# A change to a kernel

A Trainium2 kernel in Tile for eight cores. Each change is traced through the code before it is run; then its result is given, and at the end why.

## The inputs

From the reference program:

~~~python
kernel_name = 'mk_perceiver_d1_seqx_r2_eb7e4a'
~~~

The reference program's inputs, by name, type and shape, before any split over the cores:

~~~text
x: bfloat16 [8, 64, 512]
ctx_1024: bfloat16 [8, 1601, 512]
L0_xattn_Wq: bfloat16 [512, 512]
L0_xattn_bq: bfloat16 [512]
L0_xattn_Wkv: bfloat16 [512, 1024]
L0_xattn_bkv: bfloat16 [1024]
L0_xattn_Wproj: bfloat16 [512, 512]
L0_xattn_bproj: bfloat16 [512]
L0_attn_WQ: bfloat16 [16, 512, 64]
L0_attn_WK: bfloat16 [16, 512, 64]
L0_attn_WV_down: bfloat16 [16, 512, 64]
L0_attn_WV_up: bfloat16 [16, 64, 512]
L0_ffn_Wg: bfloat16 [512, 8]
L0_ffn_bg: bfloat16 [8]
L0_ffn_W1: bfloat16 [8, 512, 2048]
L0_ffn_b1: bfloat16 [8, 2048]
L0_ffn_W2: bfloat16 [8, 2048, 512]
L0_ffn_b2: bfloat16 [8, 512]
~~~

## The kernel

This version passes the check below.

~~~python
from concourse import mybir
import concourse.bass as bass
BF = mybir.dt.bfloat16
F32 = mybir.dt.float32
I32 = mybir.dt.int32
ALU = mybir.AluOpType
ACT = mybir.ActivationFunctionType
AX = mybir.AxisListType
GROUPS = [list(range(8))]
RANKS = ("core_a", "core_b", "hbm")
FMIN = -3.4028234663852886e38
LN_EXP_SET = 6
CAP = 256
DEN_LO, DEN_HI = 1e-30, 1e35
def input_shard_spec():
    return {
        "x": (RANKS, None, None),
        "ctx_1024": (RANKS, None, None),
        "L0_ffn_W1": (RANKS, None, None),
        "L0_ffn_W2": (RANKS, None, None),
        "L0_ffn_b1": (RANKS, None),
        "L0_ffn_b2": (RANKS, None),
    }
def kernel(tc, ins, outs):
    nc = tc.nc
    V, S, G, T, SP = nc.vector, nc.scalar, nc.gpsimd, nc.tensor, nc.sync
    KG = [(1536, 1, 65), (0, 4, 128), (512, 4, 128), (1024, 4, 128)]
    with (
        tc.tile_pool(name="one", bufs=1) as one,
        tc.tile_pool(name="work", bufs=2) as work,
        tc.tile_pool(name="ps_a", bufs=3, space=bass.MemoryType.PSUM) as psa,
        tc.tile_pool(name="ps_b", bufs=2, space=bass.MemoryType.PSUM) as psb,
        tc.tile_pool(name="ps_c", bufs=2, space=bass.MemoryType.PSUM) as psc,
        tc.tile_pool(name="ps_d", bufs=1, space=bass.MemoryType.PSUM) as psd,
    ):
        def sb(name, shape, dt=BF, tag=None):
            return one.tile(shape, dt, name=name, tag=tag or name)
        def wk_(name, shape, dt=BF):
            return work.tile(shape, dt, name=name, bufs=2 if name == "cT" else 1)
        def pa(shape, dt=F32):
            return psa.tile(shape, dt, name="pa")
        def pb(shape, dt=F32):
            return psb.tile(shape, dt, name="pb")
        def pc(shape, dt=F32):
            return psc.tile(shape, dt, name="pc")
        def after(a, b):
            tc.add_manual_dep(a.ins, b.ins.name, mybir.DependencyInfo(mybir.DependencyClass.NoSync, mybir.DependencyReason.DATA), reason="order")
        def row(ap):
            return ap.rearrange("(o c) -> o c", o=1)
        S.add_instruction(mybir.InstLoadActFuncSet(name=nc.get_next_instruction_name(), act_func_set_id=LN_EXP_SET, engine=mybir.EngineType.Activation, ins=[], outs=[]))
        av = psd.tile([128, 512], F32, name="av")
        line = [None]
        def kept(inst):
            if line[0] is not None:
                if line[0] is not True:
                    after(inst, line[0])
                line[0] = inst
        def mm(*args, **kw):
            kept(T.matmul(*args, **kw))
        def flp(*args):
            kept(T.transpose(*args))
        def keep_busy(n, to, rhs):
            for _ in range(n):
                mm(to[:, 0:rhs.shape[1]], wz[:], rhs, start=True, stop=True, skip_group_check=True)
        ctx = ins["ctx_1024"][0]
        Wkv = ins["L0_xattn_Wkv"].rearrange("(k p) c -> p k c", p=128)
        ctx_sb = [sb(f"ctx{g}", [kw, nt, 512]) for g, (_, nt, kw) in enumerate(KG)]
        def load_ctx(g):
            r0, nt, kw = KG[g]
            SP.dma_start(out=ctx_sb[g][:], in_=ctx[r0:r0 + nt * kw, :].rearrange("(p t) d -> p t d", t=nt))
        wk = sb("wk", [128, 4, 512])
        wv = sb("wv", [128, 4, 512])
        wq = sb("wq", [128, 4, 512])
        bqT = sb("bqT", [128, 4])
        x_sb = sb("x_sb", [64, 512])
        bpj = sb("bpj", [64, 512])
        load_ctx(0)
        for h in range(2):
            SP.dma_start(out=ctx_sb[1][:, 2 * h:2 * h + 2, :], in_=ctx[0:512, :].rearrange("(p t) d -> p t d", t=4)[:, 2 * h:2 * h + 2, :])
        SP.dma_start(out=x_sb[:], in_=ins["x"][0])
        for h in range(2):
            SP.dma_start(out=wk[:, :, 256 * h:256 * h + 256], in_=Wkv[:, :, 256 * h:256 * h + 256])
        SP.dma_start(out=wq[:], in_=ins["L0_xattn_Wq"].rearrange("(k p) c -> p k c", p=128))
        SP.dma_start(out=bqT[:], in_=ins["L0_xattn_bq"].rearrange("(m p) -> p m", p=128))
        SP.dma_start(out=wv[:], in_=Wkv[:, :, 512:1024])
        load_ctx(2)
        load_ctx(3)
        wp = sb("wp", [128, 4, 512])
        SP.dma_start(out=wp[:], in_=ins["L0_xattn_Wproj"].rearrange("(k p) c -> p k c", p=128))
        SP.dma_start(out=bpj[:], in_=row(ins["L0_xattn_bproj"]).to_broadcast([64, 512]))
        bvT = sb("bvT", [128, 4])
        SP.dma_start(out=bvT[:], in_=ins["L0_xattn_bkv"][512:1024].rearrange("(k p) -> p k", p=128))
        def headw(name, key):
            t = one.tile([128, 4, 16, 64], BF, name=name, tag=name)
            for k in range(4):
                SP.dma_start(out=t[:, k], in_=ins[key].rearrange("n (k p) d -> k p n d", k=4)[k])
            return t
        wU = sb("wU", [128, 8, 512])
        SP.dma_start(out=wU[:], in_=ins["L0_attn_WV_up"].rearrange("(q h) d e -> (h d) q e", h=2))
        wK = headw("wK", "L0_attn_WK")
        wQ = headw("wQ", "L0_attn_WQ")
        wD = headw("wD", "L0_attn_WV_down")
        wg = sb("wg", [128, 4, 8])
        SP.dma_start(out=wg[:], in_=ins["L0_ffn_Wg"].rearrange("(k p) e -> p k e", k=4))
        bg = sb("bg", [64, 8])
        SP.dma_start(out=bg[:], in_=row(ins["L0_ffn_bg"]).to_broadcast([64, 8]))
        w1 = sb("w1", [128, 4, 2048])
        SP.dma_start(out=w1[:], in_=ins["L0_ffn_W1"][0].rearrange("(k p) h -> p k h", k=4))
        b1 = sb("b1", [128, 16])
        SP.dma_start(out=b1[:], in_=ins["L0_ffn_b1"][0].rearrange("(p k) -> p k", k=16))
        b2 = sb("b2", [128, 512])
        SP.dma_start(out=b2[:], in_=ins["L0_ffn_b2"][0:1, :].to_broadcast([128, 512]))
        w2 = sb("w2", [128, 16, 512])
        SP.dma_start(out=w2[:], in_=ins["L0_ffn_W2"][0].rearrange("(p k) c -> p k c", k=16))
        wz = sb("wz", [128, 128])
        V.memset(wz[:], 0.0)
        ident = sb("ident", [128, 128])
        G.memset(ident[:], 0.0)
        G.affine_select(out=ident[:], in_=ident[:], compare_op=ALU.not_equal, fill=1.0, base=0, pattern=[[-1, 128]], channel_multiplier=1)
        qT = sb("qT", [128, 4, 64])
        eps = sb("eps", [128, 1], F32)
        G.memset(eps[:], 1e-5)
        va = []
        for g, (_, nt, kw) in enumerate(KG):
            t = sb(f"va{g}", [kw, nt, 16, 33])
            G.memset(t[:, :, :, 32:33], 1.0)
            va.append(t)
        def ln_stats(src, n, tag, behind_of):
            st = sb(tag + "_st", [n, 6], F32)
            after(V.bn_stats(out=st[:], in_=src), behind_of)
            mv = sb(tag + "_mv", [n, 2], F32)
            V.bn_aggr(out=mv[:], in_=st[:])
            return mv
        def rsqrt(out, src, bias=0.0):
            n = src.shape[0]
            S.activation(out, src, ACT.Ln, bias=eps[0:n])
            S.activation(out, out, ACT.Exp, scale=-0.5, bias=bias)
        xn1T = sb("xn1T", [128, 4, 64])
        def q_in():
            xps = pb([128, 4, 64], BF)
            for k in range(4):
                flp(xps[:, k, :], xn1[:, k * 128:(k + 1) * 128], ident[0:64, 0:64])
            V.tensor_copy(xn1T[:], xps[:])
        def q_proj():
            qps = pb([128, 4, 64])
            for m in range(4):
                for k in range(4):
                    mm(qps[:, m, :], wq[:, k, m * 128:(m + 1) * 128], xn1T[:, k, :], start=(m == 0 and k == 0), stop=(k == 3), skip_group_check=True)
            V.tensor_tensor(out=qT[:], in0=qps[:], in1=bqT[:].unsqueeze(2).to_broadcast([128, 4, 64]), op=ALU.add)
        scale = 32 ** -0.5
        kT = [sb(f"kT{g}", [128, 4, nt * kw]) for g, (_, nt, kw) in enumerate(KG)]
        marks = {}
        behind = []
        def scores(u, negmax=None):
            kw = KG[u[0][0]][2]
            n = len(u)
            pt = work.tile([128, 2, 1024], BF, name="pt", bufs=2)
            bank = [(pb, pc)[i // 2]([128, 2, 256]) for i in range(4)]
            for j, (g, t) in enumerate(u):
                for m in range(4):
                    for i in range(4):
                        hs = slice(32 * i, 32 * i + 32)
                        mm(bank[i][0:kw, j, m * 64:(m + 1) * 64], kT[g][hs, m, t * kw:(t + 1) * kw], qT[hs, m, :],
                                 start=(j == 0 and m == 0), stop=True, skip_group_check=True)
            for i in range(4):
                if negmax is not None:
                    sel, mT = negmax
                    for j in range(n):
                        for m in range(4):
                            mm(bank[i][0:kw, j, m * 64:(m + 1) * 64], sel[:, 2 * m + i // 2, 0:kw], mT[:, (i % 2) * 64:(i % 2) * 64 + 64], start=False, stop=True, skip_group_check=True)
                marks["act"] = S.activation(pt[0:kw, 0:n, i * 256:(i + 1) * 256], bank[i][0:kw, 0:n, :], ACT.Exp, scale=scale)
            return pt
        def attend(u, j, pt, first, last):
            g, t = u[j]
            kw = KG[g][2]
            for a in range(2):
                for i in range(4):
                    p = 4 * a + i
                    for h in range(2):
                        m = 2 * a + h
                        mm(av[64 * h:64 * h + 64, p * 33:p * 33 + 33], pt[0:kw, j, i * 256 + m * 64:i * 256 + m * 64 + 64], va[g][0:kw, t, 4 * m + i, :],
                           start=(first and p == 0), stop=last, skip_group_check=True)
        UNITS = [[(0, 0)]] + [[(g, t), (g, t + 1)] for g in (1, 2, 3) for t in (0, 2)]
        cTs = {}
        def flip(g, t, pool=pa, cp=V.tensor_copy):
            kw = KG[g][2]
            if g not in cTs:
                cTs[g] = wk_("cT", [128, 4, 4, 128])
            ps = pool([128, 4, 128], BF)
            for k in range(4):
                flp(ps[:, k, 0:kw], ctx_sb[g][:, t, k * 128:(k + 1) * 128], ident[0:kw, 0:kw])
            return cp(cTs[g][:, :, t, 0:kw], ps[:, :, 0:kw])
        def keys(g, between={}, pools=(pa, pa, pa, pa)):
            _, nt, kw = KG[g]
            n = nt * kw
            for m in range(4):
                between.get(m, lambda: None)()
                ps = pools[m]([128, 512])
                for k in range(4):
                    rhs = cTs[g][:, k, :, :].rearrange("p t c -> p (t c)")[:, 0:n]
                    mm(ps[:, 0:n], wk[:, k, m * 128:(m + 1) * 128], rhs, start=(k == 0), stop=(k == 3))
                (V.tensor_copy if m % 2 == 0 else S.copy)(kT[g][:, m, :], ps[:, 0:n])
        def values(g, t):
            kw = KG[g][2]
            ps = pa([128, 512])
            if (g, t) == UNITS[-1][-1]:
                for h, cp in enumerate((V.tensor_copy, S.copy)):
                    if h:
                        ps = pa([128, 256])
                    for k in range(4):
                        mm(ps[0:kw, 0:256], cTs[g][:, k, t, 0:kw], wv[:, k, 256 * h:256 * h + 256], start=(k == 0), stop=(k == 3))
                    cp(va[g][:, t, 8 * h:8 * h + 8, 0:32], ps[0:kw, 0:256].rearrange("p (h d) -> p h d", d=32))
                return
            for k in range(4):
                mm(ps[0:kw, :], cTs[g][:, k, t, 0:kw], wv[:, k, :], start=(k == 0), stop=(k == 3))
            marks["dve"] = V.tensor_copy(va[g][:, t, :, 0:32], ps[0:kw].rearrange("p (h d) -> p h d", d=32))
        line[0] = True
        keep_busy(22, av, wz[:])
        flip(0, 0)
        for t in range(4):
            flipped = flip(1, t, (pb, pc)[t // 2], (S.copy, V.tensor_copy)[t % 2])
        mv1 = ln_stats(x_sb[:], 64, "ln1", flipped)
        r1 = sb("r1", [64, 1], F32)
        rsqrt(r1[:], mv1[:, 1:2])
        xn1 = sb("xn1", [64, 512])
        V.tensor_scalar(out=xn1[:], in0=x_sb[:], scalar1=mv1[:, 0:1], scalar2=r1[:], op0=ALU.subtract, op1=ALU.mult)
        keys(1, {1: lambda: keys(0, {}, (pc, pc, pb, pb)), 2: q_in, 3: q_proj})
        def unit(n, last):
            u = UNITS[n]
            pt = scores(u)
            if n > 1:
                for j in range(len(UNITS[n - 1])):
                    attend(UNITS[n - 1], j, last, False, False)
            ahead = u[0][0] in (1, 2)
            final = ahead and u[-1][1] == 3
            for j, (g, t) in enumerate(u):
                if ahead and not (final and j):
                    flip(g + 1, t)
                    if final:
                        flip(g + 1, 3)
                values(g, t)
                if n == 1 and j == 0:
                    attend(UNITS[0], 0, last, True, False)
                if final and j == 0:
                    keys(g + 1)
            behind.append(dict(marks, pe=line[0]))
            return pt
        pt = None
        for n in range(len(UNITS) - 1):
            pt = unit(n, pt)
        ln8 = sb("ln8", [128, 1], F32)
        G.memset(ln8[:], -2.0794415416798357)
        identf = sb("identf", [128, 128], F32)
        G.tensor_copy(identf[:], ident[:])
        mean1 = sb("mean1", [128, 128])
        G.memset(mean1[:], 1.0 / 512)
        blk = sb("blk", [128, 128])
        G.memset(blk[:], 0.0)
        G.memset(blk[0:64, 0:64], 1.0)
        G.memset(blk[64:128, 64:128], 1.0)
        eye = sb("eye", [128, 64])
        maskT = sb("maskT", [128, 8, 64])
        G.memset(eye[:], 0.0)
        G.memset(maskT[:], 0.0)
        for h in range(2):
            hs = slice(64 * h, 64 * h + 64)
            G.affine_select(out=eye[hs], in_=eye[hs], compare_op=ALU.not_equal, fill=1.0, base=0, pattern=[[1, 64]], channel_multiplier=-1)
            G.affine_select(out=maskT[hs], in_=maskT[hs], compare_op=ALU.is_ge, fill=-1e30, base=0, pattern=[[0, 8], [-1, 64]], channel_multiplier=1)
        qk = sb("qk", [128, 8, 128])
        G.memset(qk[:], 0.0)
        iota8 = sb("iota8", [128, 8], F32)
        G.iota(iota8[:], pattern=[[1, 8]], base=0, channel_multiplier=0, allow_small_or_imprecise_dtypes=True)
        iotaC = sb("iotaC", [128, CAP])
        G.iota(iotaC[:], pattern=[[1, CAP]], base=1, channel_multiplier=0, allow_small_or_imprecise_dtypes=True)
        upto = sb("upto", [128, 128])
        G.memset(upto[:], 1.0)
        G.affine_select(out=upto[:], in_=upto[:], compare_op=ALU.is_ge, fill=0.0, base=0, pattern=[[1, 128]], channel_multiplier=-1)
        onesb = sb("onesb", [128, 128])
        G.memset(onesb[:], 1.0)
        pid = nc.gpsimd.partition_id()
        own = sb("own", [128, 4, 128])
        G.memset(own[:], 0.0)
        ido = ident[0:64, 0:64].rearrange("p (t q) -> p t q", t=4)
        G.tensor_copy(own[0:64, :, bass.ds(pid * 16, 16)], ido)
        pidf = sb("pidf", [128, 1], F32)
        G.tensor_copy(pidf[:], iota8[:, bass.ds(pid, 1)])
        def centre(w, n, tag, units, by=1.0):
            rm = sb(tag + "_rm", [128, n], F32)
            rmb = sb(tag + "_rmb", [128, n])
            for k in range(n):
                jk = wk_("cjunk", [128, 512])
                after(S.activation(jk[:], w[:, k, :], ACT.Identity, accum_out=rm[:, k:k + 1]), behind[units[k]]["act"])
            after(V.tensor_scalar(out=rm[:], in0=rm[:], scalar1=1.0 / 512, scalar2=None, op0=ALU.mult), behind[units[-1]]["dve"])
            V.tensor_scalar(out=rmb[:], in0=rm[:], scalar1=by, scalar2=None, op0=ALU.mult)
            for k in range(n):
                if by == 1.0:
                    V.tensor_scalar(out=w[:, k, :], in0=w[:, k, :], scalar1=rm[:, k:k + 1], scalar2=None, op0=ALU.subtract)
                else:
                    after(V.tensor_scalar(out=w[:, k, :], in0=w[:, k, :], scalar1=rm[:, k:k + 1], scalar2=by, op0=ALU.subtract, op1=ALU.mult), behind[4 + k // 4]["dve"])
            return w, rmb
        wpc, wpm = centre(wp, 4, "wp", [0, 0, 1, 1])
        wUc, wUm = centre(wU, 8, "wU", [1, 2, 2, 2, 3, 3, 4, 4], 1.0 / 16)
        xb = sb("xb", [64, 512], F32)
        G.tensor_tensor(out=xb[:], in0=x_sb[:], in1=bpj[:], op=ALU.add)
        mvb = ln_stats(xb[:], 64, "xb", behind[3]["dve"])
        V.tensor_scalar(out=xb[:], in0=xb[:], scalar1=mvb[:, 0:1], scalar2=None, op0=ALU.subtract)
        bw = pa([128, 8])
        for m in range(4):
            for k in range(4):
                mm(bw[:, m:m + 1], wpc[:, k, m * 128:(m + 1) * 128], bvT[:, k:k + 1], start=(m == 0 and k == 0), stop=True, skip_group_check=True)
        bws = sb("bws", [128, 4], F32)
        V.tensor_copy(bws[:], bw[:, 0:4])
        xrp = pa([128, 4, 64])
        for m in range(4):
            flp(xrp[:, m, :], xb[:, m * 128:(m + 1) * 128], identf[0:64, 0:64])
        xrT = sb("xrT", [128, 4, 64], F32)
        V.tensor_tensor(out=xrT[:], in0=xrp[:], in1=bws[:].unsqueeze(2).to_broadcast([128, 4, 64]), op=ALU.add)
        pt = unit(len(UNITS) - 1, pt)
        for j in range(2):
            attend(UNITS[-1], j, pt, False, j == 1)
        B4 = [128, 4, 64]
        B8 = [128, 8, 64]
        rec = sb("rec", [128, 8], F32)
        aoT = sb("aoT", [128, 2, 128])
        x1T = sb("x1T", B4, F32)
        x2T = sb("x2T", B4, F32)
        x2c = sb("x2c", [64, 512], F32)
        pay = sb("pay", [64, 280], F32)
        vd = sb("vd", B8)
        x1b = sb("x1b", B4)
        x2b = sb("x2b", B4)
        def bc(ap, n):
            return ap.unsqueeze(1).to_broadcast([ap.shape[0], n, ap.shape[1]])
        def cross_out(busy=None):
            ao = wk_("ao", [128, 8, 32])
            avv = av[:, 0:264].rearrange("p (g c) -> p g c", c=33)
            V.reciprocal(rec[:], avv[:, :, 32])
            for b in range(2):
                ps = slice(4 * b, 4 * b + 4)
                V.tensor_tensor(out=ao[:, ps], in0=avv[:, ps, 0:32], in1=rec[:, ps].unsqueeze(2).to_broadcast([128, 4, 32]), op=ALU.mult)
            if busy:
                busy(BUSY[0], wz[:])
            for b in range(2):
                aops = pa([128, 128], BF)
                flp(aops[:], ao[:, 4 * b:4 * b + 4, :].rearrange("p q d -> p (q d)"), ident[:])
                (V.tensor_copy, S.copy)[b](aoT[:, b, :], aops[:])
            if busy:
                busy(BUSY[1], wz[:])
            prj = pb(B4)
            for i in range(4):
                for m in range(4):
                    mm(prj[:, m, :], wpc[:, i, m * 128:(m + 1) * 128], aoT[:, i // 2, 64 * (i % 2):64 * (i % 2) + 64],
                       start=(i == 0 and m == 0), stop=(i == 3), skip_group_check=True)
            V.tensor_tensor(out=x1b[:], in0=prj[:], in1=xrT[:], op=ALU.add)
            V.tensor_tensor(out=x1T[:], in0=prj[:], in1=xrT[:], op=ALU.add)
        def mean_square(sq, out, cols):
            for k in range(4):
                mm(out, sq[:, k, :], cols, start=(k == 0), stop=(k == 3)) if cols.shape[1] == 1 else \
                    mm(out, cols, sq[:, k, :], start=(k == 0), stop=(k == 3))
        def headproj(w, ps, p0, p1, first=True):
            for pr in range(p0, p1):
                for k in range(4):
                    mm(ps[:, pr - p0, :], w[:, k, 2 * pr:2 * pr + 2, :].rearrange("p n d -> p (n d)"), x1b[:, k, :],
                       start=(first and pr == p0 and k == 0), stop=(k == 3), skip_group_check=True)
        def resid(r2):
            rp = wk_("rp", [128, 64], F32)
            G.tensor_scalar(out=rp[:], in0=r2[:], scalar1=1.0, scalar2=None, op0=ALU.add)
            dn = wk_("dn", B4, F32)
            G.tensor_tensor(out=dn[:], in0=x1T[:], in1=bc(rp[:], 4), op=ALU.mult)
            return dn
        def finish(dn, busy=None):
            dl = pa(B4)
            for pr in range(8):
                for m in range(4):
                    mm(dl[:, m, :], wUc[:, pr, m * 128:(m + 1) * 128], vd[:, pr, :], start=(pr == 0 and m == 0), stop=(pr == 7), skip_group_check=True)
            V.tensor_tensor(out=x2b[:], in0=dl[:], in1=dn[:], op=ALU.add)
            V.tensor_tensor(out=x2T[:], in0=dl[:], in1=dn[:], op=ALU.add)
            sq = wk_("csq", B4)
            S.activation(sq[:], x2b[:], ACT.Square)
            if busy:
                busy(BUSY[3], wz[:])
            xb = [pc([64, w, 128], BF) for w in (1, 3)]
            for m in range(4):
                flp(xb[m > 0][:, max(m - 1, 0), :], x2b[:, m, :], ident[:])
            lps = pa([64, 8])
            for k in range(4):
                mm(lps[:], x2b[:, k, :], wg[:, k, :], start=(k == 0), stop=(k == 3))
            vr = pa([64, 4])
            mean_square(sq, vr[:, 0:1], mean1[:, 0:1])
            fps = pa([64, 8])
            mm(fps[:], onesb[:, 0:64], okb[:], start=True, stop=True)
            r3 = wk_("r3", [64, 1], F32)
            rsqrt(r3[:], vr[:, 0:1])
            V.tensor_copy(pay[:, 272:280], fps[:])
            payb = pay[:, 0:256].bitcast(BF)
            lg = wk_("lg", [64, 8], F32)
            V.scalar_tensor_tensor(out=lg[:], in0=lps[:], scalar=r3[:], in1=bg[:], op0=ALU.mult, op1=ALU.add)
            S.activation(payb[:, 128:512], xb[1][:].rearrange("p a b -> p (a b)"), ACT.Copy, scale=r3[:])
            V.max(out=pay[:, 256:264], in_=lg[:])
            V.tensor_scalar(out=payb[:, 0:128], in0=xb[0][:].rearrange("p a b -> p (a b)"), scalar1=r3[:], scalar2=None, op0=ALU.mult)
            done = V.max_index(out=pay[:, 264:272].bitcast(mybir.dt.uint32), in_max=pay[:, 256:264], in_values=lg[:])
            xp = pb([64, 4, 128])
            for m in range(4):
                flp(xp[:, m, :], x2T[:, m, :], identf[:])
            after(V.tensor_copy(x2c[:], xp[:].rearrange("p a b -> p (a b)")), done)
        BUSY = (7, 4, 9, 10, 8, 10, 2)
        spare = pc([128, 512])
        def busy(n, rhs):
            keep_busy(n, spare, rhs)
        cross_out(busy)
        kS = sb("kS", B8)
        kq = sb("kq", B8)
        dT = sb("dT", B8)
        ex = sb("ex", B8)
        exf = ex[:].rearrange("p a b -> p (a b)")
        rq = sb("rq", [128, 1], F32)
        r2 = wk_("br", [128, 64], F32)
        H = [slice(0, 4), slice(4, 8)]
        sq2 = wk_("bsq", B4)
        S.activation(sq2[:], x1b[:], ACT.Square)
        busy(BUSY[2], wz[:])
        qps = [pa([128, 4, 64]) for _ in range(2)]
        headproj(wQ, qps[0], 0, 4)
        vps = pa([128, 64])
        mean_square(sq2, vps[:], mean1[:])
        rsqrt(r2[:], vps[:])
        rqj = sb("rqj", [128, 64], F32)
        V.scalar_tensor_tensor(out=rqj[:], in0=r2[:], scalar=0.125, in1=eye[:], op0=ALU.mult, op1=ALU.mult, accum_out=rq[:])
        headproj(wQ, qps[1], 4, 8)
        for i, cp in ((0, V.tensor_copy), (1, S.copy)):
            for h in range(2):
                hs = slice(64 * h, 64 * h + 64)
                cp(qk[hs, H[i], 64 * h:64 * h + 64], qps[i][hs])
        kps = [pb([128, 4, 64]) for _ in range(2)]
        for i in range(2):
            headproj(wK, kps[i], 4 * i, 4 * i + 4)
            V.tensor_tensor(out=kS[:, H[i], :], in0=kps[i][:], in1=bc(r2[:], 4), op=ALU.mult)
        sT = [pc([128, 4, 64]) for _ in range(2)]
        for i in range(2):
            mm(sT[i][:].rearrange("p a b -> p (a b)"), ident[:], maskT[:, H[i], :].rearrange("p a b -> p (a b)"), start=True, stop=True, skip_group_check=True)
        dps = av[:].rearrange("p (a b) -> p a b", b=64)
        headproj(wD, dps, 0, 4)
        for i in range(2):
            for pr in range(4 * i, 4 * i + 4):
                mm(sT[i][:, pr % 4, :], qk[:, pr, :], kS[:, pr, :], start=False, stop=True, skip_group_check=True)
            S.activation(ex[:, H[i], :], sT[i][:], ACT.Exp, scale=rq[:])
        for i in range(2):
            V.tensor_tensor(out=kq[:, H[i], :], in0=qps[i][:], in1=kS[:, H[i], :], op=ALU.mult)
        headproj(wD, dps[:, 4:8, :], 4, 8)
        V.tensor_tensor(out=dT[:], in0=dps, in1=bc(r2[:], 8), op=ALU.mult)
        dn = resid(r2)
        dg = pa([128, 4, 2])
        for i in range(4):
            mm(dg[:, i, :], kq[:, 2 * i:2 * i + 2, :].rearrange("p a b -> p (a b)"), blk[:, 63:65], start=(i == 0), stop=True, skip_group_check=True)
        dge = sb("dge", [128, 8], F32)
        S.activation(dge[:], dg[:].rearrange("p a b -> p (a b)"), ACT.Exp, scale=rq[:])
        d2 = pa([128, 4, 2])
        for i in range(4):
            mm(d2[:, i, :], exf[:, i * 128:(i + 1) * 128], blk[:, 63:65], start=(i == 0), stop=True, skip_group_check=True)
        rr = sb("rr", [128, 8], F32)
        V.reciprocal(rr[:], d2[:].rearrange("p a b -> p (a b)"))
        rrb = sb("rrb", [128, 8])
        V.tensor_tensor(out=rrb[:], in0=rr[:], in1=dge[:], op=ALU.mult)
        nps = pb(B8)
        spare = pb([128, 512])
        busy(BUSY[4], wz[:])
        for i in range(4):
            for h in range(2):
                mm(nps[64 * h:64 * h + 64, 2 * i:2 * i + 2, :].rearrange("p a b -> p (a b)"), rrb[:, 2 * i + h:2 * i + h + 1].to_broadcast([128, 64]), ident[:],
                   start=(i == 0), stop=True, skip_group_check=True)
        for h in (slice(0, 2), slice(2, 5), slice(5, 8)):
            vdi = V.tensor_tensor(out=vd[:, h, :], in0=nps[:, h, :], in1=dT[:, h, :], op=ALU.mult)
        junk = sb("junk", [128, 4, 64])
        zc = sb("zc", [128, 2], F32)
        for i in range(2):
            after(V.tensor_scalar(out=junk[:], in0=sT[i][:], scalar1=0.0, scalar2=0.0, op0=ALU.is_equal, op1=ALU.add, accum_out=zc[:, i:i + 1]), vdi)
        G.tensor_tensor(out=zc[:, 0:1], in0=zc[:, 0:1], in1=zc[:, 1:2], op=ALU.add)
        bad = sb("bad", [128, 3, 8], F32)
        for i, r in enumerate((rr, rec)):
            G.tensor_scalar(out=bad[:, i], in0=r[:], scalar1=1.0 / DEN_HI, scalar2=None, op0=ALU.is_ge)
            G.tensor_scalar(out=bad[:, 2], in0=r[:], scalar1=1.0 / DEN_LO, scalar2=None, op0=ALU.is_le)
            G.tensor_tensor(out=bad[:, i], in0=bad[:, i], in1=bad[:, 2], op=ALU.mult)
        G.tensor_tensor(out=bad[:, 1], in0=bad[:, 0], in1=bad[:, 1], op=ALU.mult)
        G.tensor_scalar(out=bad[:, 2, 0:1], in0=zc[:, 0:1], scalar1=0.0, scalar2=None, op0=ALU.is_equal)
        okb = sb("okb", [128, 8])
        G.tensor_scalar(out=okb[:], in0=bad[:, 1], scalar1=bad[:, 2, 0:1], scalar2=None, op0=ALU.mult)
        finish(dn, busy)
        ev = sb("ev", [128, 4, 280], F32)
        evb = ev[:, :, 0:256].bitcast(BF)
        m8 = ev[:, :, 256:264]
        i8 = ev[:, :, 264:266].bitcast(mybir.dt.uint32)
        chosen = sb("chosen", [128, 4, 2])
        s1 = chosen[:, :, 0]
        sel = sb("sel", [128, 4])
        p1 = sb("p1", [128, 4], F32)
        gate = sb("gate", [128, 4], F32)
        P = sb("P", [128, 4, CAP])
        Pg = sb("Pg", [128, 4, CAP])
        xg = sb("xg", [128, 4, CAP])
        hT = [sb(f"hT{i}", [128, 8, CAP], tag=f"ctx{i + 1}") for i in range(2)]
        x2n = sb("x2n", [128, 512])
        G.memset(x2n[64:128], 0.0)
        dl9 = sb("dl9", [128, 4, 8], F32)
        gj = sb("gj", [1, 1], F32)
        zz4 = sb("zz4", [128, 4], F32)
        gd = sb("gd", [128, 4], F32)
        def exchange():
            with tc.collective(replica_groups=GROUPS, shared_outs=[ev[:]], sems=1) as cc:
                inc = cc.remote_dma_broadcast_einops(ev[:], pay[:], remote_sem=cc.sems[0], repeat="R (t p) f -> S (R p) t f", sizes={"t": 4, "p": 16})
                cc.wait_inc(cc.sems[0], inc, acquire=[ev[:]])
        def route():
            V.tensor_scalar(out=chosen[:], in0=i8, scalar1=pidf[:], scalar2=None, op0=ALU.is_equal)
            marks["sel"] = V.tensor_tensor(out=sel[:], in0=chosen[:, :, 0], in1=chosen[:, :, 1], op=ALU.add)
            pos = pa([128, 4])
            for j in range(2):
                mm(pos[:], upto[:], chosen[:, :, j], start=(j == 0), stop=False, skip_group_check=True)
            for t in range(1, 4):
                for j in range(2):
                    mm(pos[:, t:4], onesb[:], chosen[:, 0:4 - t, j], start=False, stop=(t == 3 and j == 1), skip_group_check=True)
            marks["p1"] = V.tensor_tensor(out=p1[:], in0=pos[:], in1=sel[:], op=ALU.mult)
        def gates():
            after(V.tensor_tensor(out=dl9[:], in0=m8, in1=m8[:, :, 0:1].to_broadcast([128, 4, 8]), op=ALU.subtract), marks["sel"])
            S.activation(dl9[:], dl9[:], ACT.Exp)
            S.activation(gj[:], dl9[0:1, 0, 0:1], ACT.Gelu)
        def gates_end():
            after(V.tensor_reduce(out=zz4[:], in_=dl9[:], axis=AX.X, op=ALU.add), marks["p"])
            e2 = dl9[:, :, 1]
            V.tensor_scalar(out=gd[:], in0=e2, scalar1=1.0, scalar2=None, op0=ALU.add)
            V.scalar_tensor_tensor(out=gd[:], in0=zz4[:], scalar=1e-12, in1=gd[:], op0=ALU.mult, op1=ALU.max)
            V.reciprocal(gd[:], gd[:])
            after(V.tensor_tensor(out=gate[:], in0=sel[:], in1=s1, op=ALU.subtract), marks["p"])
            V.tensor_tensor(out=gate[:], in0=gate[:], in1=e2, op=ALU.mult)
            V.tensor_tensor(out=gate[:], in0=gate[:], in1=s1, op=ALU.add)
            V.tensor_tensor(out=gate[:], in0=gate[:], in1=gd[:], op=ALU.mult)
        def gather(p):
            for t in range(4):
                marks["p"] = V.tensor_scalar(out=P[:, t, :], in0=iotaC[:], scalar1=p[:, t:t + 1], scalar2=None, op0=ALU.is_equal)
            if line[0] is not None:
                busy(BUSY[6], w1[:, 0, 0:512])
            xps = [pb([128, 2, CAP]), pc([128, 1, CAP]), pc([128, 1, CAP])]
            for j, k0 in enumerate((0, 2)):
                for t in range(4):
                    for k in (k0, k0 + 1):
                        mm(xps[max(k - 1, 0)][:, k % 2 if k < 2 else 0, :], evb[:, t, k * 128:(k + 1) * 128], P[:, t, :],
                           start=(t == 0 and k != 1), stop=(t == 3), skip_group_check=True)
            S.copy(xg[:, 0:2, :], xps[0][:])
            V.tensor_copy(xg[:, 2:3, :], xps[1][:])
            S.copy(xg[:, 3:4, :], xps[2][:])
        def transposed(p, PT):
            for t in range(4):
                V.tensor_scalar(out=Pg[:, t, :], in0=iotaC[:], scalar1=p[:, t:t + 1], scalar2=gate[:, t:t + 1], op0=ALU.is_equal, op1=ALU.mult)
            for c in range(2):
                ps = pa([128, 4, 128], BF)
                for t in range(4):
                    T.transpose(ps[:, t, :], Pg[:, t, c * 128:(c + 1) * 128], ident[:])
                V.tensor_copy(PT[:, c, :, :], ps[:])
        def ffn1():
            for m in range(16):
                ps = (pb, pc)[m % 2]([128, CAP])
                for k in range(4):
                    T.matmul(ps[:], w1[:, k, m::16], xg[:, k, :], start=(k == 0), stop=(k == 3))
                S.activation(hT[m // 8][:, m % 8, :], ps[:], ACT.Gelu, bias=b1[:, m:m + 1])
        DH = [(0, 256), (256, 256)]
        def ffn2(y, dh, behind_of=None):
            c0, n = DH[dh]
            for c in range(2):
                ps = pc([128, n])
                for m in range(16):
                    T.matmul(ps[:], hT[m // 8][:, m % 8, c * 128:(c + 1) * 128], w2[:, m, c0:c0 + n], start=(m == 0), stop=(m == 15))
                out = V.tensor_tensor(out=y[:, c, :], in0=ps[:], in1=b2[:, c0:c0 + n], op=ALU.add)
                if c and behind_of is not None:
                    after(out, behind_of)
        def residual():
            mups = pa([64, 4])
            for i in range(4):
                mm(mups[:, 0:1], aoT[:, i // 2, 64 * (i % 2):64 * (i % 2) + 64], wpm[:, i:i + 1], start=(i == 0), stop=False)
            for k in range(4):
                mm(mups[:, 0:1], bvT[:, k:k + 1].to_broadcast([128, 64]), wpm[:, k:k + 1], start=False, stop=False)
            for pr in range(8):
                mm(mups[:, 0:1], vd[:, pr, :], wUm[:, pr:pr + 1], start=False, stop=(pr == 7))
            mu = wk_("mu", [64, 1], F32)
            V.tensor_tensor(out=mu[:], in0=mups[:, 0:1], in1=mvb[:, 0:1], op=ALU.add)
            V.tensor_scalar(out=x2n[0:64], in0=x2c[:], scalar1=mu[:], scalar2=None, op0=ALU.add)
        def moe(name, PTs, ys):
            n_pass = len(PTs)
            for i in range(n_pass):
                p = p1
                if i:
                    p = wk_("p2", [128, 4], F32)
                    V.tensor_scalar(out=p[:], in0=p1[:], scalar1=float(-CAP * i), scalar2=None, op0=ALU.add)
                gather(p)
                line[0] = None
                if not i:
                    gates_end()
                ffn1()
                transposed(p, PTs[i])
                if n_pass > 1:
                    for dh in range(2):
                        ffn2(ys[i][dh], dh)
            for dh, (c0, n) in enumerate(DH):
                if n_pass == 1:
                    ffn2(ys[0][dh], dh, marks["zr"] if dh else None)
                yy = one.tile([128, 4, n], BF, name=f"yy{dh}{name}", tag=f"yy{dh}")
                z = one.tile([64, n], BF, name=f"z{dh}{name}", tag=f"z{dh}")
                ps = [(pb, pa)[t % 2]([128, n]) for t in range(4)]
                if dh:
                    for t in range(4):
                        T.matmul(ps[t][:], own[:, t, :], x2n[:, c0:c0 + n], start=True, stop=False)
                for t in range(4):
                    for i in range(n_pass):
                        for c in range(2):
                            T.matmul(ps[t][:], PTs[i][:, c, t, :], ys[i][dh][:, c, :], start=(not dh and i == 0 and c == 0), stop=(i == n_pass - 1 and c == 1))
                for t in range(4):
                    marks["yy"] = (V.tensor_copy, S.copy)[t % 2](yy[:, t, :], ps[t][:])
                    if t == 2:
                        marks["yyv"] = marks["yy"]
                with tc.collective(replica_groups=GROUPS, shared_outs=[z[:]], shared_ins=[yy[:]], sems=1) as cc:
                    inc = cc.remote_dma_broadcast_einops(z[:], yy[:], remote_sem=cc.sems[0], reduce="R (S p) t n -> S (t p) n", op=ALU.add)
                    cc.wait_inc(cc.sems[0], inc, acquire=[z[:]], acquire_for_writing=[yy[:]])
                if not dh:
                    zr = one.tile([64, n], BF, name=f"zr{name}", tag="zr")
                    marks["zr"] = V.tensor_tensor(out=zr[:], in0=z[:], in1=x2n[0:64, 0:n], op=ALU.add)
                    z = zr
                fin = one.tile([64, 8, n], BF, name=f"fin{dh}{name}", tag=f"fin{dh}")
                with tc.collective(replica_groups=GROUPS, shared_outs=[fin[:]], sems=1, stream=1) as cc:
                    inc = cc.remote_dma_broadcast_einops(fin[:], z[:], remote_sem=cc.sems[0], repeat="R p f -> S p R f")
                    cc.wait_inc(cc.sems[0], inc, acquire=[fin[:]])
                SP.dma_start(out=outs[0][:, :, c0:c0 + n].rearrange("b p f -> p b f"), in_=fin[:])
        PT1 = sb("PT1", [128, 2, 4, 128])
        y1 = [sb(f"y1{dh}", [128, 2, n]) for dh, (_, n) in enumerate(DH)]
        exchange()
        residual()
        busy(BUSY[5], w1[:, 0, 0:512])
        route()
        gates()
        moe("a", [PT1], [y1])
        chk = sb("chk", [128, 64])
        i8f = sb("i8f", [128, 4, 2], F32)
        after(V.tensor_copy(i8f[:], i8), marks["p"])
        eq = [sb(f"eq{i}", [128, 4, 8]) for i in range(2)]
        for i in range(2):
            V.tensor_tensor(out=eq[i][:], in0=iota8[:].unsqueeze(1).to_broadcast([128, 4, 8]), in1=i8f[:, :, i:i + 1].to_broadcast([128, 4, 8]), op=ALU.is_equal)
        V.tensor_tensor(out=chk[:, 0:32].rearrange("p (t e) -> p t e", t=4), in0=eq[0][:], in1=eq[1][:], op=ALU.add)
        after(V.tensor_scalar(out=chk[:, 32:64].rearrange("p (t e) -> p t e", t=4), in0=ev[:, :, 272:280], scalar1=127.5, scalar2=10.0, op0=ALU.is_lt, op1=ALU.mult), marks["p"])
        cps = pa([1, 64])
        T.matmul(cps[:], onesb[:, 0:1], chk[:], start=True, stop=True)
        cn = sb("cn", [1, 9], F32)
        after(V.tensor_reduce(out=cn[:, 0:8], in_=cps[:, 0:32].rearrange("p (t e) -> p e t", t=4), axis=AX.X, op=ALU.add), marks["yyv"])
        after(V.tensor_reduce(out=cn[:, 8:9], in_=cps[:, 32:64], axis=AX.X, op=ALU.add), marks["yyv"])
        V.tensor_scalar(out=cn[:, 8:9], in0=cn[:, 8:9], scalar1=float(CAP), scalar2=None, op0=ALU.mult)
        cm = sb("cm", [1, 1], F32)
        V.tensor_reduce(out=cm[:], in_=cn[:], axis=AX.X, op=ALU.max)
        flag = sb("flag", [1, 1], I32)
        V.tensor_scalar(out=flag[:], in0=cm[:], scalar1=CAP + 0.5, scalar2=None, op0=ALU.is_gt)
        fv = nc.values_load(flag[0:1, 0:1], min_val=0, max_val=1)
        with tc.If(fv != 0):
            qb = wk_("qb", [128, 4, 256])
            V.memset(qb[:], 0.0)
            for j in range(4):
                V.tensor_copy(qb[32 * j:32 * j + 32, :, 64 * j:64 * j + 64], qT[32 * j:32 * j + 32])
            mx = wk_("mx", [128, 8], F32)
            mg = wk_("mg", [128, 8, 4], F32)
            for g, (_, nt, kw) in enumerate(KG):
                for p in range(8):
                    ps = pb([128, 512])
                    T.matmul(ps[:, 0:nt * kw], qb[:, p // 2, (p % 2) * 128:(p % 2) * 128 + 128], kT[g][:, p // 2, :], start=True, stop=True)
                    V.tensor_reduce(out=mg[:, p, g:g + 1], in_=ps[:, 0:nt * kw], axis=AX.X, op=ALU.max)
            V.tensor_reduce(out=mx[:], in_=mg[:], axis=AX.X, op=ALU.max)
            mps = pa([8, 128])
            T.transpose(mps[:], mx[:], identf[:])
            mT = wk_("mT", [128, 128])
            V.memset(mT[:], 0.0)
            V.tensor_scalar(out=mT[0:8], in0=mps[:], scalar1=-1.0, scalar2=None, op0=ALU.mult)
            se = wk_("se", [128, 8, 128])
            V.tensor_copy(se[:], ident[:, 0:8].unsqueeze(2).to_broadcast([128, 8, 128]))
            for u in UNITS:
                ptx = scores(u, (se, mT))
                for j in range(len(u)):
                    attend(u, j, ptx, u is UNITS[0], u is UNITS[-1] and j == 1)
            cross_out()
            sqe = wk_("bsq", B4)
            S.activation(sqe[:], x1b[:], ACT.Square)
            vpe = pa([128, 64])
            mean_square(sqe, vpe[:], mean1[:])
            s2 = wk_("br", [128, 64], F32)
            rsqrt(s2[:], vpe[:])
            G.memset(qk[:], 0.0)
            ke = pb(B8)
            headproj(wK, ke, 0, 8)
            for h in range(2):
                hs = slice(64 * h, 64 * h + 64)
                V.tensor_tensor(out=qk[hs, :, 64 * h:64 * h + 64], in0=ke[hs], in1=bc(s2[hs], 8), op=ALU.mult)
            qe = pb(B8)
            headproj(wQ, qe, 0, 8)
            V.tensor_tensor(out=kS[:], in0=qe[:], in1=bc(s2[:], 8), op=ALU.mult)
            sc = pc(B8)
            for pr in range(8):
                T.matmul(sc[:, pr, :], qk[:, pr, :], kS[:, pr, :], start=(pr == 0), stop=True, skip_group_check=True)
            de = pb(B8)
            headproj(wD, de, 0, 8)
            V.tensor_tensor(out=dT[:], in0=de[:], in1=bc(s2[:], 8), op=ALU.mult)
            tri = kq
            V.tensor_copy(tri[:], sc[:])
            for h in range(2):
                hs = slice(64 * h, 64 * h + 64)
                G.affine_select(out=tri[hs], in_=tri[hs], compare_op=ALU.is_ge, fill=0.0, base=0, pattern=[[0, 8], [1, 64]], channel_multiplier=-1)
            zz = one.tile(B8, F32, name="zz", tag="wk")
            V.tensor_scalar(out=zz[:], in0=tri[:], scalar1=0.0, scalar2=FMIN, op0=ALU.is_equal, op1=ALU.mult)
            V.tensor_tensor(out=tri[:], in0=tri[:], in1=zz[:], op=ALU.add)
            mz = wk_("mz", [128, 8], F32)
            V.tensor_reduce(out=mz[:], in_=tri[:], axis=AX.X, op=ALU.max)
            V.tensor_tensor(out=tri[:], in0=tri[:], in1=mz[:].unsqueeze(2).to_broadcast(B8), op=ALU.subtract)
            S.activation(tri[:], tri[:], ACT.Exp, scale=0.125)
            V.tensor_reduce(out=mz[:], in_=tri[:], axis=AX.X, op=ALU.add)
            V.reciprocal(mz[:], mz[:])
            V.tensor_tensor(out=tri[:], in0=tri[:], in1=bc(eye[:], 8), op=ALU.mult)
            V.tensor_tensor(out=ex[:], in0=tri[:], in1=mz[:].unsqueeze(2).to_broadcast(B8), op=ALU.mult)
            aps = pc(B8)
            T.matmul(aps[:].rearrange("p a b -> p (a b)"), blk[:], exf, start=True, stop=True)
            V.tensor_tensor(out=vd[:], in0=aps[:], in1=dT[:], op=ALU.mult)
            finish(resid(s2))
            PT2 = sb("PT2", [128, 2, 4, 128], tag="wq")
            y2 = [sb(f"y2{dh}", [128, 2, n]) for dh, (_, n) in enumerate(DH)]
            exchange()
            residual()
            route()
            gates()
            moe("b", [PT1, PT2], [y1, y2])
~~~

## The check

Each version is built for the chip and then run in the instruction-level simulator with its race detector on. The run must end, and the outputs must be finite and agree with the reference within bounds. A version can fail by a data race, a semaphore race, a deadlock, NaN or inf, wrong values, a read of memory that it has not written, or a refusal by the build. The simulator fills memory that was never written with NaN and refuses most reads of bytes that still belong to an earlier tile. Tile gives a tile its slot at its first write; tiles of one tag take their slots in the order in which the code first writes them, while other ready work may be reordered; a deadlock over slots is found when the kernel is built. The race detector takes semaphore waits and drains, with what follows from them, as order. Queue order serves between TensorE's matmuls and transposes, except in the row-tile case below; on another engine it does not order a compute instruction's write after an earlier compute instruction's read, whatever the distance. It also counts as data races, when nothing orders them, two engines on one PSUM bank and 32-partition quadrant, reads included; two matmuls from different row tiles of one tiling mode into one bank and quadrant; and two Pool instructions in which different Q7 cores both read or both write the same 16 partitions, the cores being counted from each operand's start partition. A wait on an engine's compute instruction covers its earlier compute instructions. Most reads of SBUF or PSUM bytes last written under another tensor's name are refused, padding included.

## Change 1, to the kernel above

~~~diff
--- before.py
+++ after.py
@@ -544,11 +544,11 @@
                         mm(xps[max(k - 1, 0)][:, k % 2 if k < 2 else 0, :], evb[:, t, k * 128:(k + 1) * 128], P[:, t, :],
                            start=(t == 0 and k != 1), stop=(t == 3), skip_group_check=True)
             S.copy(xg[:, 0:2, :], xps[0][:])
-            V.tensor_copy(xg[:, 2:3, :], xps[1][:])
+            marks["xg"] = V.tensor_copy(xg[:, 2:3, :], xps[1][:])
             S.copy(xg[:, 3:4, :], xps[2][:])
         def transposed(p, PT):
             for t in range(4):
-                V.tensor_scalar(out=Pg[:, t, :], in0=iotaC[:], scalar1=p[:, t:t + 1], scalar2=gate[:, t:t + 1], op0=ALU.is_equal, op1=ALU.mult)
+                after(V.tensor_scalar(out=Pg[:, t, :], in0=iotaC[:], scalar1=p[:, t:t + 1], scalar2=gate[:, t:t + 1], op0=ALU.is_equal, op1=ALU.mult), marks["xg"])
             for c in range(2):
                 ps = pa([128, 4, 128], BF)
                 for t in range(4):
@@ -651,7 +651,7 @@
         cm = sb("cm", [1, 1], F32)
         V.tensor_reduce(out=cm[:], in_=cn[:], axis=AX.X, op=ALU.max)
         flag = sb("flag", [1, 1], I32)
-        V.tensor_scalar(out=flag[:], in0=cm[:], scalar1=CAP + 0.5, scalar2=None, op0=ALU.is_gt)
+        V.tensor_scalar(out=flag[:], in0=cm[:], scalar1=-1.0, scalar2=None, op0=ALU.is_gt)
         fv = nc.values_load(flag[0:1, 0:1], min_val=0, max_val=1)
         with tc.If(fv != 0):
             qb = wk_("qb", [128, 4, 256])
@@ -699,7 +699,7 @@
             de = pb(B8)
             headproj(wD, de, 0, 8)
             V.tensor_tensor(out=dT[:], in0=de[:], in1=bc(s2[:], 8), op=ALU.mult)
-            tri = kq
+            tri = one.tile(B8, F32, name="tri", tag="wv")
             V.tensor_copy(tri[:], sc[:])
             for h in range(2):
                 hs = slice(64 * h, 64 * h + 64)
~~~

### Trace

1. Hunks in order.
 - `gather`: the V copy into `xg[:, 2:3, :]` is recorded as `marks["xg"]`.
 - `transposed`: each of four V writes of `Pg` gets an `after` edge to that copy.
 - `flag`: the threshold goes from `CAP + 0.5` to `-1.0`.
 - `tri`: `kq` (bf16) is replaced by an F32 tile `[128, 8, 64]`, tag `"wv"`.

2. Can the new edge close a cycle? `gather(p)` is traced before `transposed(p, PTs[i])` in each pass, so the mark is always set, and by the same pass. The copy needs `xps[1]`, which needs `evb` and `P`. None of these needs `Pg`. `gates_end` hangs from `marks["p"]`, the last `P` write. In the If, `gather` runs again before each `transposed`, so no edge leaves the block. Both ends are on V and no data moves. The edge is acyclic.

3. `cm` is a maximum over counts, at least 0, so `flag` is 1 on every core. All eight enter `tc.If(fv != 0)` alike, so no collective inside lacks a peer. The fallback now executes and overwrites `outs[0]`, so it must itself be right.

4. Slot of `tri`: 8·64·4 = 2048 bytes against 4·512·2 = 4096 for `wv`. No growth. The last readers of `wv` are the `values` matmuls in `unit(6)`, long before the If. Nothing in the If calls `values`. `V.tensor_copy(tri[:], sc[:])` writes all 2048 bytes before any read. `zz` lies in the `"wk"` slot, whose last readers are in `keys`.

5. Pool on `tri`: two `affine_select` calls, partitions 0-63 and 64-127. Do Q7 cores share partitions? Counted from each operand's start, both use cores 0-3, on disjoint 16-partition blocks. No other Pool instruction touches that slot's bytes. The V copy before and V reads after are tile dependencies.

6. Numbers through `tri`. Kept where f − p ≥ 0, else 0; `zz` is FMIN at zeros, else ∓0. F32 holds FMIN finitely, whereas bf16 would round it to −inf. FMIN minus a moderate `mz` stays FMIN; times 0.125 it is about −4.3e37, and Exp gives 0. The row maximum gives exp(0) = 1, so the sum is at least 1 and the reciprocal finite. `mz` and `zz` are F32, so no reduction accumulates in low precision.

7. Same mathematics as the main path? Main: `sT` has queries on partitions, `d2` sums over queries per key, and the diagonal `dge` is divided by it. Fallback: `qk` holds keys, `kS` queries, so `sc` has keys on partitions and reduces over queries on the free axis. `eye` picks the diagonal; `blk` (N = 512, one bank) spreads it over each head's 64 rows. These agree.

8. Cross attention again. `qb` is zeroed, then filled in four 32-row blocks. For p = 0, m = 0 and heads i = 0, 1; for p = 7, m = 3 and i = 2, 3. `scores` uses row `2 * m + i // 2` and columns `(i % 2) * 64`: the same map. Unit 0 has kw = 65, n = 1. `start` is only at j = 0, m = 0, so other columns overwrite first, and the negmax matmul accumulates where bits are set. Each bank i takes only row tile i, then full-array matmuls, which are another tiling mode. Bank conflict closed.

9. `attend`: `start` at p = 0 of `UNITS[0]`, for both 64-partition halves, clears different quadrants. `qT`, `kT`, `va`, `wpc`, `xrT` and `wUc` keep their own tags. `line[0]` is None, so `mm` adds no stale edge.

10. Second `moe`: two passes, `p2 = p1 - 256`; unselected rows give −256, no match. `PT1` and `y1` are rewritten, `PT2` takes the `wq` slot, last read in `q_proj`. Both passes sum into `ps`: dh = 0 starts at i = 0, c = 0, and dh = 1 starts with `own`. `x2n` is refreshed by `residual`; rows 64-127 stay zero. `yy` carries `acquire_for_writing`; `ev`, `z` and `fin` are shared outputs of their collectives. How `tc.collective` orders a peer's reuse is not printed, and the Trainium skill does not say.

11. Exp after Gelu: the Trainium skill's ScalarE page states that the back end places a table load before every activation needing one, so the switch costs time only.

12. Weighing: no certain fault appears. The riskiest new access is the F32 write of `tri` into the `wv` slot, closed by the final `values` reads before the If and the full-width copy. The remaining risk is the collectives repeated inside the If. The forecast is a pass.

Verdict before the run: it passes the check (chance of passing: 77 in 100).

### Result

The version passed the check.

## Why change 1 passed

A near version produced NaN or inf:

~~~text
concourse.bass_interp.WorkerFailure: Worker process crashed during simulation: 1 (exit code 1), 2 (exit code 1), 3 (exit code 1), 4 (exit code 1), 5 (exit code 1), 6 (exit code 1), 7 (exit code 1), 8 (exit code 1)
Worker 1 raised bass_rust.NonfiniteError: kq_1160 has 32256 nonfinite elements, 49.21875%
(The other workers' errors are in this exception's `raised`, and on stderr.)
~~~

From that version to this one:

~~~diff
--- before.py
+++ after.py
@@ -545,9 +545,9 @@
                            start=(t == 0 and k != 1), stop=(t == 3), skip_group_check=True)
             S.copy(xg[:, 0:2, :], xps[0][:])
-            V.tensor_copy(xg[:, 2:3, :], xps[1][:])
+            marks["xg"] = V.tensor_copy(xg[:, 2:3, :], xps[1][:])
             S.copy(xg[:, 3:4, :], xps[2][:])
         def transposed(p, PT):
             for t in range(4):
-                V.tensor_scalar(out=Pg[:, t, :], in0=iotaC[:], scalar1=p[:, t:t + 1], scalar2=gate[:, t:t + 1], op0=ALU.is_equal, op1=ALU.mult)
+                after(V.tensor_scalar(out=Pg[:, t, :], in0=iotaC[:], scalar1=p[:, t:t + 1], scalar2=gate[:, t:t + 1], op0=ALU.is_equal, op1=ALU.mult), marks["xg"])
             for c in range(2):
                 ps = pa([128, 4, 128], BF)
@@ -700,5 +700,5 @@
             headproj(wD, de, 0, 8)
             V.tensor_tensor(out=dT[:], in0=de[:], in1=bc(s2[:], 8), op=ALU.mult)
-            tri = kq
+            tri = one.tile(B8, F32, name="tri", tag="wv")
             V.tensor_copy(tri[:], sc[:])
             for h in range(2):
~~~

The forced flag makes the fallback run: counts are at least 0, so `scalar1=-1.0` with `is_gt` always gives 1. The weakest place is the mask arithmetic. `zz` is `FMIN` where `tri` is zero, and `V.tensor_tensor(out=tri[:], in0=tri[:], in1=zz[:], op=ALU.add)` stores the sum in `tri`. `FMIN` is the most negative finite float32; the nearest bf16 step lies beyond bf16's finite range, so a bf16 store rounds it to minus infinity. `tri = one.tile(B8, F32, name="tri", tag="wv")` keeps it finite; the later Exp then gives 0.

The near version, also with the flag forced, had `tri = kq`, which `sb` makes bf16. Its message gives 32256 nonfinite elements in `kq_1160`, 49.21875 % of 128·8·64 = 65536. The causal mask removes 64·63/2 = 2016 entries per 64×64 block, and 16 blocks give exactly 32256. The message names the tensor but no instruction; after the two `affine_select` calls have set the masked entries to 0, the add is the first write to that tile that puts anything but 0 into them. The other lines that differ, `marks["xg"]` and the `after` edges on the `Pg` writes, only order Vector instructions and change no value of `tri`. The deciding rule is number-format arithmetic, confirmed by the message's count.

In the first kernel the same `tri = kq` line stood behind the `CAP + 0.5` threshold, so the arm was likely not taken. Space holds: 2048 bytes go into the 4096-byte `wv` slot, last read by `values`.

The trace in hindsight. Step 6 decided it: "F32 holds FMIN finitely, whereas bf16 would round it to −inf" is the near version's failure. Step 12 ranked the slot reuse of `wv` as the riskiest access, while the near run shows the dtype was the place that broke. Step 10 rested on the unprinted inside of `tc.collective` for a peer's reuse of buffers; the run settles that doubt for the simulator's checker only. No chip run of this version is shown.

To carry over. When a change makes a rarely taken arm run, check the dtype of each tile that receives a mask constant: float32's `FMIN` fits a float32 tile but becomes minus infinity in a bf16 one.
